# A change to a kernel

A Trainium2 kernel in raw Bass. Each change is traced through the code before it is run; then its result is given, and at the end why.

## The inputs

The reference program's inputs, by name, type and shape:

~~~text
L0_attn_a_x: float32 [2, 1024, 512]
L0_attn_a_w_in: float32 [2560, 512]
L0_attn_a_w_out: float32 [512, 512]
L0_attn_b_Wq1: float32 [512, 512]
L0_attn_b_Wq2: float32 [512, 512]
L0_attn_b_Wk: float32 [512, 512]
L0_attn_b_Wv: float32 [512, 512]
L0_attn_b_Wlam: float32 [512, 16]
L0_attn_b_Wo: float32 [512, 512]
L0_ffn_w_gate_up: float32 [4096, 512]
L0_ffn_w_proj: float32 [512, 2048]
~~~

## The kernel

This version passes the check below. Parts that the changes do not touch are left out, as marked.

~~~python
from contextlib import ExitStack
import concourse.bass as bass
from concourse import mybir
F32 = mybir.dt.float32
F32R = mybir.dt.float32r
BF16 = mybir.dt.bfloat16
F16 = mybir.dt.float16
ALU = mybir.AluOpType
ACT = mybir.ActivationFunctionType
AX = mybir.AxisListType
ds = bass.ds
P = 128
D = 512
NB, S = 2, 1024
NT = NB * S
BLK = 512
NBLK = NT // BLK
TPB = BLK // P
KT = D // P
HEADS, HD = 16, 32
CH = 64
NCH = BLK // CH
HID = 4 * D
MT = HID // P
GROUP = 64
FLOOR = 1e-6
LN_EPS = 1e-5
RMS_EPS = 1.1920928955078125e-07
UP = 1024.0
class Steps:
    def __init__(self, eng, sem, per=0, before=0, turn=0):
        self.eng, self.sem, self.per, self.before, self.turn, self.k = eng, sem, per, before, turn, 0
    def did(self, ins):
        ins.then_inc(self.sem, 1)
        self.k += 1
        return ins
    def value(self):
        return self.before + self.turn * self.per + self.k
    def settle(self):
        self.eng.wait_ge(self.sem, self.value())
class Norm:
    def __init__(self, nc, ctx, tag, core, rows=None):
        sem = lambda n: ctx.enter_context(nc.semaphore(f"{tag}_{n}"))
        sb = lambda n, w, dt=F32: ctx.enter_context(nc.sbuf_tensor(f"{tag}_{n}", [P, w], dt))
        self.core = core
        self.stats_seen = sem("stats_seen")
        self.var_ready, self.root_ready = sem("var_ready"), sem("root_ready")
        self.rows_ready, self.turned, self.high_stored, self.stored = (
            sem("rows_ready"), sem("turned"), sem("high_stored"), sem("stored"))
        self.stats, self.mv = sb("stats", TPB * 6), sb("mv", TPB * 2)
        self.var, self.root, self.inv = sb("var", TPB), sb("root", TPB), sb("inv", TPB)
        self.rows = rows or [sb(f"rows{i}", D) for i in range(2)]
# ... lines 53 to 80 left out
    def half(self, blk, which, t):
        h = self.core["hT16"]
        return h[:, ds(blk * (2 * KT * BLK) + which * KT * BLK, KT * BLK)].rearrange(
            "p (k t) -> p k t", k=KT)[:, :, t * P:(t + 1) * P]
    def bank(self, t):
        return self.core["norm_banks"][t % 2][:, :].rearrange("p (k t) -> p k t", k=KT)
    def act(self, eng, blk, turn, split):
        eng.wait_ge(self.var_ready, turn + 1)
        eng.activation(self.root[:, :], self.var[:, :], ACT.Sqrt).then_inc(self.root_ready, 1)
        for t in range(TPB):
            eng.wait_ge(self.turned, turn * TPB + t + 1)
            if split:
                eng.activation(self.half(blk, 0, t), self.bank(t), ACT.Copy).then_inc(self.high_stored, 1)
            else:
                h = self.core["hT"][:, ds(blk * (KT * BLK), KT * BLK)].rearrange(
                    "p (k t) -> p k t", k=KT)[:, :, t * P:(t + 1) * P]
                eng.activation(h, self.bank(t), ACT.Copy).then_inc(self.stored, 1)
    def pe(self, eng, turn):
        for t in range(TPB):
            eng.wait_ge(self.rows_ready, turn * TPB + t + 1)
            if t >= 2:
                eng.wait_ge(self.stored, turn * TPB + t - 1)
            for k in range(KT):
                last = eng.transpose(self.bank(t)[:, k, :], self.rows[t % 2][:, k * P:(k + 1) * P],
                                     self.core["ident"][:, :])
            last.then_inc(self.turned, 1)
def phase_start(nc, core, x_in):
    with ExitStack() as ctx:
        sem = lambda n: ctx.enter_context(nc.semaphore(n))
# ... lines 110 to 114 left out
        def _(sp):
            for i in range(NBLK):
                sp.dma_start(core["x"][:, i * TPB * D:(i + 1) * TPB * D].rearrange("p (t d) -> p t d", t=TPB),
                             x_in[i * BLK:(i + 1) * BLK, :].rearrange("(t p) d -> p t d", p=P)
                             ).then_inc(loaded[i], 16)
        @block.gpsimd
        def _(pool):
            pool.memset(core["ident"][:, :], 0.0).then_inc(zeroed, 1)
            pool.memset(core["ones"][:, :], 1.0).then_inc(ones_ready, 1)
            pool.memset(core["headones"][:, :], 0.0).then_inc(zeroed, 1)
            pool.memset(core["groupones"][:, :], 0.0).then_inc(zeroed, 1)
            pool.wait_ge(zeroed, 3)
            pool.affine_select(out=core["ident"][:, :], in_=core["ident"][:, :], compare_op=ALU.not_equal,
                               fill=1.0, base=0, pattern=[[-1, P]], channel_multiplier=1).then_inc(const_ready, 1)
        @block.vector
        def _(dve):
# ... lines 131 to 149 left out
        def _(act):
            for i in range(NBLK):
                norm.act(act, i, i, False)
        @block.tensor
        def _(pe):
            pe.wait_ge(const_ready, 1)
            for i in range(NBLK):
                if i:
                    pe.wait_ge(norm.stored, i * TPB)
                norm.pe(pe, i)
COL = {n: i * D for i, n in enumerate(("q", "k", "v", "a", "g"))}
PROJ = ("k", "v", "a", "q", "g")
def phase_gated(nc, core, w_inT, w_outT, w_guT, w_pT):
    with ExitStack() as ctx:
        sem = lambda n: ctx.enter_context(nc.semaphore("a_" + n))
        sb = lambda n, w, dt=F32: ctx.enter_context(nc.sbuf_tensor("a_" + n, [P, w], dt))
# ... lines 166 to 191 left out
        NQ = 3
        QB = KT * NQ
        block = ctx.enter_context(nc.Block())
        W = core["W"]
# ... lines 196 to 214 left out
        def _(pe):
            def output(i):
                pe.wait_ge(wo_loaded, 16)
                pe.wait_ge(y_ready, i * KT + KT)
                for t in range(TPB):
                    if t >= 2:
                        pe.wait_ge(out_added, i * TPB + t - 1)
                    for k in range(KT):
                        last = pe.matmul(bank[6 + t % 2][:, :], yT[:, k * BLK + t * P:k * BLK + (t + 1) * P],
                                         wout[:, k * D:(k + 1) * D], start=(k == 0), stop=(k == KT - 1))
                    last.then_inc(out_done, 1)
            def project(i, first):
                for c in range(KT):
                    for j, name in enumerate(PROJ):
# ... lines 229 to 240 left out
                        if 1 <= j <= NQ:
# ... lines 242 to 244 left out
                            pe.matmul(bank[5][:, :], core["groupones"][:, :], wabs[m % 2][:, :], start=True,
                                      stop=True).then_inc(group_summed, 1)
                        if j == 1 and c == 1 and not first:
                            norm.pe(pe, i - 1)
                        if j == 4:
                            pe.wait_ge(evac, i * (6 * KT) + 4 + 6 * c + 5)
                            pe.wait_ge(rms_root, i * KT + c + 1)
                            pe.matmul(bank[4][:, :], core["headones"][:, :], qq[:, :], start=True,
                                      stop=True).then_inc(rms_summed, 1)
                    if c == 0 and not first:
                        output(i - 1)
            project(0, True)
# ... lines 257 to 262 left out
        def _(act):
# ... lines 264 to 266 left out
            def piece(i, n):
                act.wait_ge(piece_loaded, i * (16 * QB) + 16 * n + 16)
                act.wait_ge(made, i * QB + n + 1)
                act.activation(wb[n % 2][:, :], stage[:, :], ACT.Copy).then_inc(w_cast, 1)
                act.wait_ge(w_cast, i * QB + n + 2)
                act.activation(wabs[n % 2][:, :], wb[n % 2][:, :], ACT.Abs).then_inc(w_abs, 1)
                act.activation(sign[n % 2][:, :], wb[n % 2][:, :], ACT.Sign).then_inc(w_sign, 1)
            def turn(i, first):
                for c in range(KT):
                    def take(j):
                        act.wait_ge(proj_done, i * (5 * KT) + 5 * c + j + 1)
                        return bank[(5 * c + j) % 4][:, :]
# ... lines 279 to 285 left out
                    act.activation(v_sb[c % 2][:, :], src, ACT.Copy).then_inc(evac, 1)
                    if c == 1 and not first:
                        norm.act(act, i - 1, i - 1, True)
                    piece(i, c * NQ + 1)
# ... lines 290 to 330 left out
        def _(dve):
# ... lines 332 to 337 left out
            v.settle()
            def finish(v, i):
                for t in range(TPB):
                    dve.wait_ge(out_done, i * TPB + t + 1)
                    xt = core["x"][:, ds(i * (TPB * D) + t * D, D)]
                    v.did(dve.tensor_tensor(xt, xt, bank[6 + t % 2][:, :], ALU.add))
                    v.settle()
                    dve.sem_inc(out_added, 1)
            def turn(v, i, first):
                did, settle = v.did, v.settle
                def quantise(n):
                    b = n % 2
                    dve.wait_ge(group_summed, i * QB + n + 1)
                    dve.wait_ge(made, i * QB + n + 1)
                    dve.tensor_scalar(sc[b][:, :], bank[5][:, :], 1.0 / GROUP, 1e-8, ALU.mult,
                                      ALU.max).then_inc(scaled, 1)
                    dve.wait_ge(scaled, i * QB + n + 2)
                    dve.scalar_tensor_tensor(hit[b][:, :], sc[b][:, :], 257.0 / 512, wabs[b][:, :],
                                             ALU.mult, ALU.is_lt).then_inc(hits, 1)
                for c in range(KT):
# ... lines 358 to 396 left out
                    settle()
                    if c == 0 and not first:
                        finish(v, i - 1)
                    did(dve.tensor_tensor(yT[:, c * BLK:(c + 1) * BLK], t1[:, :], vc[:, :], ALU.add))
                    settle()
                    dve.sem_inc(tile_used, 1)
                    dve.sem_inc(y_ready, 1)
                    if c == 0 and not first:
                        norm.dve(v, i - 1, i - 1, True)
            pre = v.k
# ... lines 407 to 413 left out
            v = Steps(dve, vec, before=pre + (NBLK - 1) * per)
            finish(v, NBLK - 1)
            norm.dve(v, NBLK - 1, NBLK - 1, True)
def phase_ffn(nc, core, tag, out):
    with ExitStack() as ctx:
        sem = lambda n: ctx.enter_context(nc.semaphore(f"{tag}_{n}"))
        sb = lambda n, w, dt=F32: ctx.enter_context(nc.sbuf_tensor(f"{tag}_{n}", [P, w], dt))
# ... lines 421 to 437 left out
        def _(pe):
# ... lines 439 to 441 left out
            def normalise(j):
                if norm:
                    pe.wait_ge(added, j * TPB + 2 * TPB)
                    norm.pe(pe, j)
            def normalised(j):
                if norm:
                    pe.wait_ge(norm.stored, j * TPB + TPB)
            def up(i, before=None):
                for m in range(MT):
                    g, u = bank[m % 2 * 2], bank[m % 2 * 2 + 1]
                    pe.wait_ge(hidden, i * MT + m + 1)
                    if out is not None and m % 4 == 0:
                        pe.wait_ge(quarter_loaded[m // 4], 32)
                    if m == 1:
# ... lines 456 to 462 left out
                    last.then_inc(made_up, 1)
                    if m == 1 and before is not None:
                        normalise(before)
                if before is not None:
                    normalised(before)
            def sum_squares(i):
                pe.wait_ge(sq_added, i * MT + MT)
                pe.wait_ge(hidden, i * MT + MT + 2)
                pe.matmul(bank[2][:, :], core["ones"][:, :], acc[:, :], start=True, stop=True).then_inc(summed, 1)
            def finish(j, following=None):
                if out is not None:
                    pe.wait_ge(down_loaded, 16)
                for m in range(MT):
                    pe.wait_ge(high, j * MT + m + 1)
                    pe.wait_ge(low, j * MT + m + 1)
                    for t in range(TPB):
                        if m == 0:
                            pe.wait_ge(added, j * TPB + t + 1)
                        for half, src in enumerate((hi, lo)):
                            last = pe.matmul(bank[4 + t][:, :], src[:, m * BLK + t * P:m * BLK + (t + 1) * P],
                                             W[:, KT * 2 * HID + m * D:KT * 2 * HID + (m + 1) * D],
                                             start=(m + half == 0), stop=(m == MT - 1 and half == 1))
                        if m == MT - 1:
                            last.then_inc(down, 1)
                    if m < MT - 1:
                        last.then_inc(halves_read, 1)
                    if m == 1 and following is not None:
                        sum_squares(following)
            up(0)
            sum_squares(0)
            up(1)
            finish(0, following=1)
            with pe.Fori(2, NBLK) as i:
                up(i, before=i - 2)
                finish(i - 1, following=i)
            normalise(NBLK - 2)
            normalised(NBLK - 2)
            finish(NBLK - 1)
            normalise(NBLK - 1)
        def square(act, i, m):
            act.wait_ge(hidden, i * MT + m + 3)
            act.wait_ge(sq_added, i * MT + m - 1) if m >= 2 else None
            act.activation(sq[m % 2][:, :], h[:, m * BLK:(m + 1) * BLK], ACT.Square).then_inc(squared, 1)
# ... lines 506 to 508 left out
            def gate(i, m):
                act.wait_ge(made_up, i * MT + m + 1)
                act.wait_ge(hidden, i * MT + m + 1)
                act.activation(sg[m % 2][:, :], bank[m % 2 * 2][:, :], ACT.Silu,
                               scale=1.0 / UP).then_inc(gated, 1)
            def root(i):
                act.wait_ge(summed, i + 1)
                act.activation(rinv[:, :], bank[2][:, :], ACT.Sqrt, bias=core["eps_up"][:, 0:1],
                               scale=1.0 / (HID * UP * UP)).then_inc(rooted, 1)
            def high_half(i, m):
                act.wait_ge(scaled, i * MT + m + 1)
                if m < MT - 1:
                    act.wait_ge(halves_read, i * (MT - 1) + m + 1)
                else:
                    act.wait_ge(down, i * TPB + TPB)
                act.activation(hi[:, m * BLK:(m + 1) * BLK], h[:, m * BLK:(m + 1) * BLK],
                               ACT.Copy).then_inc(high, 1)
# ... lines 526 to 556 left out
        def _(dve):
            dve.sem_inc(added, TPB)
            def finish(v, j):
                for t in range(TPB):
                    dve.wait_ge(down, j * TPB + TPB + t + 1)
                    xt = core["x"][:, ds(j * (TPB * D) + t * D, D)]
                    v.did(dve.scalar_tensor_tensor(xt, bank[4 + t][:, :], 1.0 / UP, xt, ALU.mult, ALU.add))
                    v.settle()
                    dve.sem_inc(added, 1)
                if norm:
                    norm.dve(v, j, j, False)
            def add_square(i, m):
                dve.wait_ge(squared, i * MT + m + 1)
                if m == 0:
                    dve.tensor_copy(acc[:, :], sq[0][:, :]).then_inc(sq_added, 1)
                else:
                    dve.wait_ge(sq_added, i * MT + m)
                    dve.tensor_tensor(acc[:, :], acc[:, :], sq[m % 2][:, :], ALU.add).then_inc(sq_added, 1)
            def gated_unit(i, m):
                dve.wait_ge(gated, i * MT + m + 1)
                dve.scalar_tensor_tensor(h[:, m * BLK:(m + 1) * BLK], bank[m % 2 * 2 + 1][:, :], 1.0 / UP,
                                         sg[m % 2][:, :], ALU.mult, ALU.mult).then_inc(hidden, 1)
            def invert(v, i):
                dve.wait_ge(rooted, i + 2)
                v.did(dve.reciprocal(rinv[:, :], rinv[:, :]))
                v.settle()
            def scale(i, m):
                hm = h[:, m * BLK:(m + 1) * BLK]
                dve.tensor_tensor(hm, hm, rinv[:, :], ALU.mult).then_inc(scaled, 1)
            def low_half(i, m):
                a, b = m * BLK, (m + 1) * BLK
                dve.wait_ge(high, i * MT + m + 1)
                dve.tensor_tensor(lo[:, a:b], h[:, a:b], hi[:, a:b], ALU.subtract).then_inc(low, 1)
            def halves(v, i):
                invert(v, i)
                for m in range(MT + 1):
                    if m < MT:
                        scale(i, m)
                    if m:
                        low_half(i, m - 1)
            def hidden_units(i):
                for m in range(MT):
                    gated_unit(i, m)
                    if m:
                        add_square(i, m - 1)
                add_square(i, MT - 1)
# ... lines 603 to 615 left out
            halves(v, 1)
            finish(v, 0)
            pre, per = v.k, 1 + TPB + (2 * TPB + 2 if norm else 0)
            with dve.Fori(2, NBLK) as i:
                v = Steps(dve, vec, per=per, before=pre - 2 * per, turn=i)
                hidden_units(i)
                halves(v, i)
                finish(v, i - 1)
                assert v.k == v.per, v.k
            v = Steps(dve, vec, before=pre + (NBLK - 2) * per)
            finish(v, NBLK - 1)
        gu = W[:, 0:KT * 2 * HID].rearrange("p (k n) -> p k n", k=KT)
        gu_dram = core["W_dram"][:, 0:KT * 2 * HID].rearrange("p (k n) -> p k n", k=KT)
        if out is None:
            @block.sync
            def _(sp):
                sp.dma_start(core["W_dram"], W[:, :]).then_inc(stored, 16)
                sp.wait_ge(stored, 16)
        else:
            @block.sync
            def _(sp):
                for q in range(4):
                    for part in range(2):
                        cols = slice(part * HID + q * D, part * HID + (q + 1) * D)
                        sp.dma_start(gu[:, :, cols], gu_dram[:, :, cols]).then_inc(quarter_loaded[q], 16)
                sp.dma_start(W[:, KT * 2 * HID:], core["W_dram"][:, KT * 2 * HID:]).then_inc(down_loaded, 16)
                with sp.Fori(0, NBLK) as i:
                    sp.wait_ge(added, i * TPB + 2 * TPB)
                    sp.dma_start(out[ds(i * BLK, BLK), :].rearrange("(t p) d -> p t d", p=P),
                                 core["x"][:, ds(i * (TPB * D), TPB * D)].rearrange("p (t d) -> p t d", t=TPB)
                                 ).then_inc(stored, 16)
                sp.wait_ge(stored, 16 * NBLK)
CQ = S // BLK
QT = S // P
HPT = P // HD
HT = HEADS // HPT
SCALE = 1.0 / HD ** 0.5
TURNS = NB * HT
UNITS = 2 * TURNS
STEPS = [(c, kt) for c in range(CQ) for kt in range(TPB * (c + 1))]
NS = len(STEPS)
ROW_SLOTS = [[(0, 0)], [(1, 0)], [(3, 0), (4, 1)], [(4, 0), (5, 1)], [(2, 0)], [(5, 0)],
             [(6, 1)], [(6, 0)], [(7, 0)], [(7, 1)], [], []]
ROWS = [row for slot in ROW_SLOTS for row in slot]
NR = len(ROWS)
assert NR == NS
HEAD_AT = [0, 2, 1, 3]
CHUNK_LAST = [max(s for s in range(NS) if STEPS[s][0] == c) for c in range(CQ)]
def step_width(s):
    c, kt = STEPS[s]
    return max(kt * P - c * BLK, 0)
def prologue_jobs():
    return [("k", 0, 0), ("k", 0, 1), ("q", 0, 0, 0), ("q", 0, 0, 1),
            ("lam", 0), ("lam", 1), ("lam", 2), ("lam", 3), ("v", 0, 0), ("v", 0, 1), ("q", 0, 1, 0),
            ("neg", 0), ("q", 0, 1, 1)]
PROLOGUE_BANKS = [0, 1, 2, 3] + [7, 6] * 5
PROLOGUE_AFTER_ROW = {1: 4, 3: 5, 5: 6, 7: 7, 9: 8, 11: 9}
def slot_jobs(u, i):
    r, w = divmod(u, 2)
    more, jobs = r + 1 < TURNS, []
    pair = r // 2 + 1
    if i == 1 and u:
        jobs.append(("den", u - 1, 1))
    if i == 5:
        jobs.append(("den", u, 0))
    if w == 0:
        if more:
            if i == 0:
                jobs.append(("k", r + 1, 0))
            if i == 2:
                jobs.append(("k", r + 1, 1))
            if i == 3:
                jobs.append(("q", r + 1, 0, 0))
            if i == 6:
                jobs.append(("q", r + 1, 0, 1))
        if r == 0 and i in (1, 4):
            jobs.append(("v", 0, 2 + i // 4))
        if r and i in (7, 8, 9, 11):
            jobs.append(("out", r - 1, {7: 4, 8: 5, 9: 6, 11: 7}[i]))
    else:
        if more and i in (0, 2):
            jobs.append(("q", r + 1, 1, i // 2))
        if pair < TURNS // 2 and i in (3, 6):
            jobs.append(("v", pair, 2 * (r % 2) + i // 6))
        if i in (9, 11):
            jobs += [("out", r, 0)] if i == 9 else [("out", r, 2), ("out", r, 3)]
        if i == 10:
            jobs.append(("out", r, 1))
    if i == 10 and u + 1 < UNITS:
        jobs.append(("neg", u + 1))
    if u in NORM_UNITS and i in NORM_SLOTS:
        jobs.append(("norm", NORM_UNITS.index(u), NORM_SLOTS.index(i)))
    return jobs
NORM_UNITS = [UNITS - 2, UNITS - 1]
NORM_SLOTS = [2, 3, 4, 6]
EPILOGUE = [("den", UNITS - 1, 1)] + [("out", TURNS - 1, t) for t in range(TPB, QT)]
EPILOGUE_BANKS = [7, 0, 1, 2, 3]
JOBS = prologue_jobs() + [j for u in range(UNITS) for i in range(NS) for j in slot_jobs(u, i)] + EPILOGUE
JOB_BANK = (PROLOGUE_BANKS[:len(prologue_jobs())] + [7] * (len(JOBS) - len(prologue_jobs()) - len(EPILOGUE))
            + EPILOGUE_BANKS)
NTH = {job: n for n, job in enumerate(JOBS)}
assert len(NTH) == len(JOBS)
ON_DVE = [job[0] in ("out", "norm") for job in JOBS]
FREED_BY_DVE = [sum(ON_DVE[:n + 1]) for n in range(len(JOBS))]
FREED_BY_ACT = [n + 1 - FREED_BY_DVE[n] for n in range(len(JOBS))]
LAST_ON_BANK = [max([m for m in range(n) if JOB_BANK[m] == JOB_BANK[n]], default=None) for n in range(len(JOBS))]
PAIR_USES = [("row", 0, n, a) for n in range(NR) for a in range(2)]
# ... lines 723 to 730 left out
PAIR_NTH = {use: n for n, use in enumerate(PAIR_USES)}
def summed_by(u, s):
    return sum(1 for t in range(NS) if STEPS[t][1]) * u + sum(1 for t in range(s + 1) if STEPS[t][1])
def phase_attention(nc, core, wq1, wq2, wk, wv, wlam, wo):
    with ExitStack() as ctx:
        sem = lambda n: ctx.enter_context(nc.semaphore("b_" + n))
        sb = lambda n, w, dt=F32: ctx.enter_context(nc.sbuf_tensor("b_" + n, [P, w], dt))
# ... lines 738 to 755 left out
        lam_dram = nc.dram_tensor("lam_rows", [HEADS, NT], F32).ap()
# ... lines 757 to 774 left out
        def strip(tile, j, lo, hi):
            return tile[j * HD:(j + 1) * HD, lo:hi]
        def heads(tile):
            return tile[:, :].rearrange("p (j q) -> p j q", j=HPT)
        def pair_banks(use):
            at = PAIR_NTH[use] % 3 * 2
            return core["psum"][:, at * BLK:(at + 2) * BLK].rearrange("p (j q) -> p j q", j=2)
        def held(u, s):
            c, kt = STEPS[s]
            if kt == 0:
                return heads(total[(u * CQ + c) % 2])
            return heads(prob[(summed_by(u, s) - 1) % 2])
        @block.sync
        def _(sp):
            def by_rows(w, h):
                return w.rearrange("(k p) n -> p k n", p=P)[:, :, h * P:(h + 1) * P]
            def key_weights(r):
                sp.dma_start(wk_sl[r % 2][:, :].rearrange("p (k n) -> p k n", k=KT),
                             by_rows(wk, r % HT)).then_inc(wk_loaded[r % 2], 16)
            def query_weights(r, w):
                dst = wq_sl[w][r % 2][:, :].rearrange("p (k n) -> p k n", k=KT)
                src = by_rows((wq1, wq2)[w], r % HT)
                for j in range(HPT):
                    sp.dma_start(dst[:, :, j * HD:(j + 1) * HD],
                                 src[:, :, HEAD_AT[j] * HD:(HEAD_AT[j] + 1) * HD]).then_inc(wq_loaded[w][r % 2], 16)
            def out_weights(r):
                sp.dma_start(wo_sl[r % 2][:, :], wo[r % HT * P:(r % HT + 1) * P, :]).then_inc(
                    wo_loaded[r % 2], 16)
            key_weights(0)
            query_weights(0, 0)
            sp.dma_start(lam_all[:, :].rearrange("p (k n) -> p k n", k=KT),
                         wlam.rearrange("(k p) n -> p k n", p=P)).then_inc(lam_loaded, 16)
            sp.dma_start(wv_all[:, :].rearrange("p (k n) -> p k n", k=KT),
                         wv.rearrange("(k p) n -> p k n", p=P)).then_inc(wv_loaded, 16)
            query_weights(0, 1)
            key_weights(1)
            query_weights(1, 0)
            query_weights(1, 1)
            out_weights(0)
            out_weights(1)
            for b in range(NB):
                sp.wait_ge(fill_copied, FREED_BY_ACT[NTH[("lam", b * CQ + CQ - 1)]])
                sp.dma_start(lam_dram[:, b * S:(b + 1) * S], yT[b][0:HEADS, :]).then_inc(lam_kept, 16)
            sp.wait_ge(lam_kept, 16 * NB)
            for r in range(TURNS):
                if r + 2 < TURNS:
                    sp.wait_ge(filled, NTH[("q", r, 1, 1)] + 1)
                    key_weights(r + 2)
                    for w in range(2):
                        query_weights(r + 2, w)
                if r:
                    sp.wait_ge(y_ready, 4 * r)
                b, h = divmod(r, HT)
                for hh in range(HPT):
                    sp.dma_start(lamT[hh * HD:(hh + 1) * HD, :],
                                 lam_dram[h * HPT + hh:h * HPT + hh + 1, b * S:(b + 1) * S].to_broadcast([HD, S])
                                 ).then_inc(lamT_loaded, 16)
                if 2 <= r + 1 < TURNS:
                    sp.wait_ge(fill_added, FREED_BY_DVE[NTH[("out", r - 1, QT - 1)]])
                    out_weights(r + 1)
        @block.tensor
        def _(pe):
            def free(n):
                m = LAST_ON_BANK[n]
                if m is not None:
                    if ON_DVE[m]:
                        pe.wait_ge(fill_added, FREED_BY_DVE[m])
                    else:
                        pe.wait_ge(fill_copied, FREED_BY_ACT[m])
            def project(weights, r, c, to):
                blk = r // HT * CQ + c
                for k in range(KT):
                    last = pe.matmul(to, weights[:, k * P:(k + 1) * P],
                                     hT[:, (blk * KT + k) * BLK:(blk * KT + k + 1) * BLK],
                                     start=(k == 0), stop=(k == KT - 1))
                return last
            def fill(job):
                n, kind = NTH[job], job[0]
                to = bank[JOB_BANK[n]]
                free(n)
                if kind == "k":
                    _, r, c = job
                    pe.wait_ge(wk_loaded[r % 2], 16 * (r // 2 + 1))
                    last = project(wk_sl[r % 2], r, c, to)
                elif kind == "q":
                    _, r, w, c = job
                    pe.wait_ge(wq_loaded[w][r % 2], 16 * HPT * (r // 2 + 1))
                    last = project(wq_sl[w][r % 2], r, c, to)
                elif kind == "lam":
                    pe.wait_ge(lam_loaded, 16)
                    for k in range(KT):
                        at = (job[1] * KT + k) * BLK
                        last = pe.matmul(to[0:HEADS, :], lam_all[:, k * HEADS:(k + 1) * HEADS], hT[:, at:at + BLK],
                                         start=(k == 0), stop=(k == KT - 1))
                elif kind == "v":
                    _, pair, part = job
                    b, h = divmod(2 * pair, HT)
                    pe.wait_ge(wv_loaded, 16)
                    for t in (2 * part, 2 * part + 1):
                        for k in range(KT):
                            at = ((b * CQ + t // TPB) * KT + k) * BLK + t % TPB * P
                            last = pe.matmul(to[:, t % 2 * 2 * P:(t % 2 + 1) * 2 * P], hT[:, at:at + P],
                                             wv_all[:, k * D + h * P:k * D + (h + 2) * P],
                                             start=(k == 0), stop=(k == KT - 1))
                elif kind == "den":
                    _, u, c = job
                    pe.wait_ge(summed, summed_by(u, CHUNK_LAST[c]))
                    for j in range(HPT):
                        rows = slice(HEAD_AT[j] * HD, (HEAD_AT[j] + 1) * HD)
                        last = pe.matmul(to[rows, :], core["ones"][:, 0:HD], heads(total[(u * CQ + c) % 2])[:, j],
                                         start=True, stop=True)
                elif kind == "neg":
                    pe.wait_ge(neg_ready, job[1] + 1)
                    last = pe.transpose(to[:, 0:P], neg2[:, :], core["ident"][:, :])
                elif kind == "out":
                    _, r, t = job
                    if t == 0:
                        pe.wait_ge(wo_loaded[r % 2], 16 * (r // 2 + 1))
                    pe.wait_ge(y_ready, 4 * r + 3 + t // TPB)
                    last = pe.matmul(to, yT[r % 2][:, t * P:(t + 1) * P], wo_sl[r % 2][:, :], start=True, stop=True)
                else:
                    _, blk, t = job
                    pe.wait_ge(turn_ready, blk * TPB + t + 1)
                    for k in range(KT):
                        last = pe.transpose(to[:, k * P:(k + 1) * P], early_rows[t % 2][:, k * P:(k + 1) * P],
                                            core["ident"][:, :])
                last.then_inc(filled, 1)
            def take_pair(use):
                n = PAIR_NTH[use]
                if n >= 3:
                    kind, u, s, a = PAIR_USES[n - 3]
                    if kind == "row":
                        pe.wait_ge(row_max, (u * NR + s) * 2 + a + 1)
                    else:
                        pe.wait_ge(exped, (u * NS + s) * 2 + a + 1)
                return pair_banks(use)
            def row(u, n):
                qt, kc = ROWS[n]
                r, w = divmod(u, 2)
                if n == 0:
                    pe.wait_ge(fill_copied, FREED_BY_ACT[NTH[("q", r, w, CQ - 1)]])
                hi = min((kc + 1) * BLK, (qt + 1) * P)
                width, diagonal = hi - kc * BLK, kc == qt // TPB
                to = [take_pair(("row", u, n, a)) for a in range(2)]
                for j in range(HPT):
                    last = pe.matmul(to[j // 2][:, j % 2, 0:width], strip(qT[w][r % 2], j, qt * P, (qt + 1) * P),
                                     strip(kT[w][r % 2], j, kc * BLK, hi), start=True, stop=not diagonal)
                    if j % 2 and not diagonal:
                        last.then_inc(row_done, 1)
                if diagonal:
                    for j in range(HPT):
                        last = pe.matmul(to[j // 2][:, j % 2, width - P:width], later_key[:, :], ident_b[:, :],
                                         start=False, stop=True)
                        if j % 2:
                            last.then_inc(row_done, 1)
            def scores(u, s):
                c, kt = STEPS[s]
                r, w = divmod(u, 2)
                off, diagonal = step_width(s), kt >= TPB * c
                to = [take_pair(("score", u, s, a)) for a in range(2)]
                for j in range(HPT):
                    pe.matmul(to[j // 2][:, j % 2, off:BLK], strip(kT[w][r % 2], j, kt * P, (kt + 1) * P),
                              strip(qT[w][r % 2], j, c * BLK + off, (c + 1) * BLK), start=True, stop=False)
                if kt == 0:
                    pe.wait_ge(bias_ready, u * CQ + c + 1)
                for j in range(HPT):
                    rows = slice(j * HD, (j + 1) * HD)
                    last = pe.matmul(to[j // 2][:, j % 2, off:BLK], ones_b[rows, :],
                                     bias[u % 2][rows, c * BLK + off:(c + 1) * BLK],
                                     start=False, stop=not diagonal)
                    if j % 2 and not diagonal:
                        last.then_inc(scored, 1)
                if diagonal:
                    for j in range(HPT):
                        last = pe.matmul(to[j // 2][:, j % 2, off:off + P], ident_b[:, :], later_key[:, :],
                                         start=False, stop=True)
                        if j % 2:
                            last.then_inc(scored, 1)
            def weigh(u, s):
                c, kt = STEPS[s]
                r, w = divmod(u, 2)
                off = step_width(s)
                first, final = kt == 0, s == CHUNK_LAST[c]
                if first and u * CQ + c:
                    pe.wait_ge(y_copied, u * CQ + c)
                if first and c == 0 and u == 0:
                    pe.wait_ge(fill_copied, FREED_BY_ACT[NTH[("q", 0, 1, 0)]])
                if first and c == 0 and w == 0 and r % 2 == 0:
                    pe.wait_ge(fill_copied, FREED_BY_ACT[NTH[("v", r // 2, 1)]])
                if first and c == 1 and w == 0 and r == 0:
                    pe.wait_ge(fill_copied, FREED_BY_ACT[NTH[("v", 0, 3)]])
                elif first and c == 0 and w == 0 and r % 2 == 0 and r:
                    pe.wait_ge(fill_copied, FREED_BY_ACT[NTH[("v", r // 2, 3)]])
                for j in range(HPT):
                    pe.wait_ge(exped, (u * NS + s) * 2 + j // 2 + 1)
                    at = kt * 2 * P + r % 2 * P + (w * 2 + j % 2) * HD
                    last = pe.matmul(bank[6][HEAD_AT[j] * HD:(HEAD_AT[j] + 1) * HD, off:BLK],
                                     v_rows[r // 2 % 2][:, at:at + HD], held(u, s)[:, j, off:BLK],
                                     start=first, stop=final)
                last.then_inc(weighed, 1)
            start = prologue_jobs()
            for job in start[0:4]:
                fill(job)
            pe.wait_ge(const_ready, 1)
            for n in range(NR):
                row(0, n)
                if n in PROLOGUE_AFTER_ROW:
                    fill(start[PROLOGUE_AFTER_ROW[n]])
            for job in start[10:]:
                fill(job)
            for u in range(UNITS):
                n = 0
                for i in range(NS):
                    scores(u, i)
                    if u * NS + i:
                        weigh(*divmod(u * NS + i - 1, NS))
                    if u + 1 < UNITS:
                        for _ in ROW_SLOTS[i]:
                            row(u + 1, n)
                            n += 1
                    for job in slot_jobs(u, i):
                        fill(job)
            weigh(UNITS - 1, NS - 1)
            for job in EPILOGUE:
                fill(job)
            pe.wait_ge(y_copied, UNITS * CQ)
            pe.wait_ge(fill_copied, FREED_BY_ACT[-1])
            for turn in range(CQ):
                norm.pe(pe, turn)
                pe.wait_ge(norm.stored, turn * TPB + TPB)
        @block.scalar
        def _(act):
            def copy_out(job):
                n, kind = NTH[job], job[0]
                src = bank[JOB_BANK[n]]
                if ON_DVE[n]:
                    if kind == "norm":
                        act.wait_ge(filled, n + 1)
                        act.activation(norm.half(job[1], 0, job[2]), src.rearrange("p (k t) -> p k t", k=KT),
                                       ACT.Copy).then_inc(high_kept, 1)
                    return
                act.wait_ge(filled, n + 1)
                if kind == "k":
                    _, r, c = job
                    half, cols = P // 2, slice(c * BLK, (c + 1) * BLK)
                    for w in range(2):
                        own = slice(w * half, (w + 1) * half)
                        other = slice((1 - w) * half, (2 - w) * half)
                        act.activation(kT[w][r % 2][own, cols], src[own, :], ACT.Copy)
                        last = act.activation(kT[w][r % 2][other, cols], src[own, :], ACT.Copy)
                elif kind == "q":
                    _, r, w, c = job
                    last = act.activation(qT[w][r % 2][:, c * BLK:(c + 1) * BLK], src, ACT.Copy)
                elif kind == "lam":
                    b, c = divmod(job[1], CQ)
                    last = act.activation(yT[b][0:HEADS, c * BLK:(c + 1) * BLK], src[0:HEADS, :], ACT.Sigmoid)
                elif kind == "v":
                    _, pair, part = job
                    last = act.activation(v_rows[pair % 2][:, part * 4 * P:(part + 1) * 4 * P], src, ACT.Copy)
                elif kind == "den":
                    _, u, c = job
                    k = u * CQ + c
                    if k >= 2:
                        act.wait_ge(y_ready, k - 1)
                    last = act.activation(rden[k % 2][:, :], src, ACT.Copy)
                else:
                    if job[1]:
                        act.wait_ge(bias_ready, job[1] * CQ)
                    last = act.activation(negT[:, :], src[:, 0:P], ACT.Copy)
                last.then_inc(fill_copied, 1)
            def weigh_out(u, c):
                k = u * CQ + c
                act.wait_ge(weighed, u * NS + CHUNK_LAST[c] + 1)
                if k >= 2:
                    act.wait_ge(y_ready, k - 1)
                act.activation(y_part[k % 2][:, :], bank[6][:, :], ACT.Copy).then_inc(y_copied, 1)
            def exps(u, s):
                c, kt = STEPS[s]
                off, g = step_width(s), u * NS + s
                if kt == 0:
                    if u:
                        act.wait_ge(filled, NTH[("den", u - 1, c)] + 1)
                elif summed_by(u, s) > 2:
                    act.wait_ge(summed, summed_by(u, s) - 2)
                    act.wait_ge(weighed, g - 1)
                for a in range(2):
                    act.wait_ge(scored, 2 * g + a + 1)
                    act.activation(held(u, s)[:, 2 * a:2 * a + 2, off:BLK], pair_banks(("score", u, s, a))[:, :, off:BLK],
                                   ACT.Exp, scale=SCALE).then_inc(exped, 1)
            for job in prologue_jobs():
                copy_out(job)
            for u in range(UNITS):
                for i in range(NS):
                    exps(u, i)
                    if i == 0 and u:
                        weigh_out(u - 1, 1)
                    if i == CHUNK_LAST[0] + 1:
                        weigh_out(u, 0)
                    if u == NORM_UNITS[0] and i == 0:
                        act.wait_ge(early_var, 1)
                        act.activation(e_root[:, :], e_var[:, :], ACT.Sqrt).then_inc(early_root, 1)
                    for job in slot_jobs(u, i):
                        copy_out(job)
            weigh_out(UNITS - 1, 1)
            for job in EPILOGUE:
                copy_out(job)
            for turn in range(CQ):
                norm.act(act, CQ + turn, turn, True)
        @block.gpsimd
        def _(pool):
            pool.memset(mask[:, :], 0.0).then_inc(pconst, 1)
            pool.wait_ge(pconst, 1)
            pool.affine_select(out=mask[:, :], in_=mask[:, :], compare_op=ALU.is_ge,
                               fill=-3e38, base=0, pattern=[[1, P]], channel_multiplier=-1).then_inc(pconst, 1)
            def spread(u):
                pool.wait_ge(fill_copied, FREED_BY_ACT[NTH[("neg", u)]])
                for c in range(CQ):
                    pool.tensor_tensor(
                        bias[u % 2][:, c * BLK:(c + 1) * BLK].rearrange("p (t q) -> p t q", t=TPB),
                        negT[:, :].unsqueeze(1).to_broadcast([P, TPB, P]),
                        select[:, c * TPB:(c + 1) * TPB].unsqueeze(2).to_broadcast([P, TPB, P]),
                        ALU.mult).then_inc(bias_ready, 1)
            def add_up(u, s):
                c, kt = STEPS[s]
                off, g, n = step_width(s), u * NS + s, summed_by(u, s)
                pool.wait_ge(exped, 2 * g + 2)
                if kt == 1:
                    pool.wait_ge(weighed, g)
                if n > 1:
                    pool.wait_ge(summed, n - 1)
                acc = heads(total[(u * CQ + c) % 2])[:, :, off:BLK]
                pool.tensor_tensor(acc, acc, held(u, s)[:, :, off:BLK], ALU.add).then_inc(summed, 1)
            pool.wait_ge(const_ready, 1)
            spread(0)
            for u in range(UNITS):
                for s in range(NS):
                    if STEPS[s][1]:
                        add_up(u, s)
                    if s == NS - 2 and u + 1 < UNITS:
                        spread(u + 1)
        @block.vector
        def _(dve):
            v = Steps(dve, vec)
            v.did(dve.memset(ones_b[:, :], 1.0))
            v.did(dve.memset(neg2[:, :], 0.0))
            for i in range(2):
                v.did(dve.memset(maxima[i][:, :], -3e38))
            dve.wait_ge(pconst, 2)
            v.did(dve.tensor_copy(later_key[:, :], mask[:, :]))
            v.did(dve.tensor_copy(ident_b[:, :], core["ident"][:, :]))
            v.did(dve.tensor_reduce(select[:, :], core["ident"][:, :].rearrange("p (g q) -> p q g", q=QT),
                                    AX.X, ALU.add))
            v.settle()
            dve.sem_inc(const_ready, 1)
            def row(u, n):
                qt, kc = ROWS[n]
                width = min(BLK, (qt + 1) * P - kc * BLK)
                for a in range(2):
                    dve.wait_ge(row_done, (u * NR + n) * 2 + a + 1)
                    dve.tensor_reduce(
                        maxima[u % 2][:, :].rearrange("p (h q c) -> p h q c", h=HPT, q=QT)[:, 2 * a:2 * a + 2, qt, kc],
                        pair_banks(("row", u, n, a))[:, :, 0:width], AX.X, ALU.max).then_inc(row_max, 1)
            def negate(u):
                dve.wait_ge(row_max, (u + 1) * 2 * NR)
                if u:
                    dve.wait_ge(filled, NTH[("neg", u - 1)] + 1)
                part_of = neg2[:, :].rearrange("p (h n q) -> p n h q", h=HPT, n=4)
                r_of = rounded[:, :].rearrange("p (h q) -> p h q", h=HPT)
                v.did(dve.tensor_reduce(part_of[:, 0], maxima[u % 2][:, :].rearrange(
                    "p (h q c) -> p h q c", h=HPT, q=QT), AX.X, ALU.max, negate=True))
                v.settle()
                for n in range(2):
                    v.did(dve.tensor_copy(r_of, part_of[:, n]))
                    v.settle()
                    v.did(dve.tensor_tensor(part_of[:, n + 1], part_of[:, n], r_of, ALU.subtract))
                    v.settle()
                dve.sem_inc(neg_ready, 1)
            def invert(u, c, half):
                k = u * CQ + c
                if half == 0:
                    dve.wait_ge(fill_copied, FREED_BY_ACT[NTH[("den", u, c)]])
                for q in (2 * half, 2 * half + 1):
                    cols = slice(q * P, (q + 1) * P)
                    v.did(dve.reciprocal(rden[k % 2][:, cols], rden[k % 2][:, cols]))
            def take(u, c):
                k, (r, w) = u * CQ + c, divmod(u, 2)
                part, yc = y_part[k % 2][:, :], yT[r % 2][:, c * BLK:(c + 1) * BLK]
                dve.wait_ge(y_copied, k + 1)
                if u == 0:
                    dve.wait_ge(lam_kept, 16 * NB)
                if w and c == 0:
                    dve.wait_ge(lamT_loaded, 16 * HPT * (r + 1))
                v.settle()
                v.did(dve.tensor_tensor(part if w else yc, part, rden[k % 2][:, :], ALU.mult))
                v.settle()
                if w:
                    v.did(dve.tensor_tensor(part, part, lamT[:, c * BLK:(c + 1) * BLK], ALU.mult))
                    v.settle()
                    v.did(dve.tensor_tensor(yc, yc, part, ALU.subtract))
                    v.settle()
                dve.sem_inc(y_ready, 1)
            def finish(job):
                n, kind = NTH[job], job[0]
                src = bank[JOB_BANK[n]]
                if kind == "out":
                    _, r, t = job
                    b, h = divmod(r, HT)
                    if h:
                        dve.wait_ge(fill_added, FREED_BY_DVE[NTH[("out", r - 1, t)]])
                    dve.wait_ge(filled, n + 1)
                    xt = x[:, (b * QT + t) * D:(b * QT + t + 1) * D]
                    dve.tensor_tensor(xt, xt, src, ALU.add).then_inc(fill_added, 1)
                else:
                    _, blk, t = job
                    dve.wait_ge(high_kept, blk * TPB + t + 1)
                    dve.tensor_tensor(norm.half(blk, 1, t), src.rearrange("p (k t) -> p k t", k=KT),
                                      norm.half(blk, 0, t), ALU.subtract).then_inc(fill_added, 1)
            def early_stats(part):
                if part == 0:
                    dve.wait_ge(fill_added, FREED_BY_DVE[NTH[("out", HT - 1, QT - 1)]])
                for t in (2 * part, 2 * part + 1):
                    v.did(dve.bn_stats(e_stats[:, 6 * t:6 * t + 6], x[:, t * D:(t + 1) * D]))
                if part == QT // 2 - 1:
                    v.settle()
                    for t in range(QT):
                        v.did(dve.bn_aggr(e_mv[:, 2 * t:2 * t + 2], e_stats[:, 6 * t:6 * t + 6]))
                    v.settle()
                    v.did(dve.tensor_scalar(e_var[:, :], e_mv[:, 1:2 * QT:2], LN_EPS, 1.0 / (UP * UP),
                                            ALU.add, ALU.mult))
                    v.settle()
                    dve.sem_inc(early_var, 1)
            def early_turn(blk, t):
                n = blk * TPB + t
                if n == 0:
                    dve.wait_ge(early_root, 1)
                    v.did(dve.reciprocal(e_inv[:, :], e_root[:, :]))
                    v.settle()
                if n >= 2:
                    dve.wait_ge(filled, NTH[("norm", *divmod(n - 2, TPB))] + 1)
                dve.tensor_scalar(early_rows[t % 2][:, :], x[:, n * D:(n + 1) * D], e_mv[:, 2 * n:2 * n + 1],
                                  e_inv[:, n:n + 1], ALU.subtract, ALU.mult).then_inc(turn_ready, 1)
            for n in range(NR):
                row(0, n)
            negate(0)
            for u in range(UNITS):
                n = 0
                for i in range(NS):
                    if i == NS - 2 and u + 1 < UNITS:
                        negate(u + 1)
                    if u + 1 < UNITS:
                        for _ in ROW_SLOTS[i]:
                            row(u + 1, n)
                            n += 1
                    if i in (2, 3) and u:
                        invert(u - 1, 1, i - 2)
                    if i == 4 and u:
                        take(u - 1, 1)
                    if i in (6, 7):
                        invert(u, 0, i - 6)
                    if i == 8:
                        take(u, 0)
                    if u == NORM_UNITS[0] - 1 and 4 <= i < 4 + QT // 2:
                        early_stats(i - 4)
                    if u in NORM_UNITS and i in NORM_SLOTS:
                        early_turn(NORM_UNITS.index(u), NORM_SLOTS.index(i))
                    for job in slot_jobs(u, i):
                        if ON_DVE[NTH[job]]:
                            finish(job)
            for half in range(2):
                invert(UNITS - 1, 1, half)
            take(UNITS - 1, 1)
            for job in EPILOGUE:
                if ON_DVE[NTH[job]]:
                    finish(job)
            dve.wait_ge(fill_added, FREED_BY_DVE[-1])
            nper = 10
            for turn in range(CQ):
                nv = Steps(dve, nvec, per=nper, turn=turn)
                norm.dve(nv, CQ + turn, turn, True)
def build(nc, x, w_inT, w_outT, wq1, wq2, wk, wv, wlam, wo, w_guT, w_pT, out, upto=4):
    nc.disable_value_cache = True
    with ExitStack() as ctx:
        sb = lambda n, w, dt=F32: ctx.enter_context(nc.sbuf_tensor(n, [P, w], dt))
        core = {
            "x": sb("x", NT // P * D), "hT": sb("hT", KT * NT),
            "ident": sb("ident", P), "ones": sb("ones", P), "headones": sb("headones", P),
            "groupones": sb("groupones", P, BF16),
            "two": sb("two", 1), "eps": sb("eps", 1), "eps_up": sb("eps_up", 1), "keep": sb("keep", NBLK),
        }
        core["hT16"] = core["hT"][:, :].bitcast(F16)
        core["psum"] = ctx.enter_context(nc.psum_tensor("psum", [P, 8 * BLK], F32))
        core["banks"] = [core["psum"][:, i * BLK:(i + 1) * BLK] for i in range(8)]
        core["norm_banks"] = core["banks"][6:8]
        phase_start(nc, core, x)
        wide = [P, KT * 2 * HID + MT * D]
        core["W_dram"] = nc.dram_tensor("ternary", wide, BF16).ap()
        if upto >= 1:
            with nc.sbuf_tensor("W", wide, BF16) as core["W"]:
                phase_gated(nc, core, w_inT, w_outT, w_guT, w_pT)
                if upto >= 2:
                    phase_ffn(nc, core, "f1", None)
        if upto >= 3:
            phase_attention(nc, core, wq1, wq2, wk, wv, wlam, wo)
        if upto >= 4:
            with nc.sbuf_tensor("W2", wide, BF16) as core["W"]:
                phase_ffn(nc, core, "f2", out)
        else:
            with nc.semaphore("dbg") as s, nc.Block() as block:
                @block.sync
                def _(sp):
                    sp.dma_start(out[:, :].rearrange("(t p) d -> p t d", p=P),
                                 core["x"][:, :].rearrange("p (t d) -> p t d", t=NT // P)).then_inc(s, 16)
                    sp.wait_ge(s, 16)
def layout(inputs):
    import numpy as _np
    a = {n: _np.asarray(v) for n, v in inputs.items()}
    turn = lambda w: _np.ascontiguousarray(w.T)
    by_turn = lambda w: _np.ascontiguousarray(
        w.reshape(D, 2, HT, P // 2).transpose(0, 2, 1, 3).reshape(D, D))
    return {
        "in_x": _np.ascontiguousarray(a["L0_attn_a_x"].reshape(NT, D)),
        "in_w_inT": turn(a["L0_attn_a_w_in"]), "in_w_outT": turn(a["L0_attn_a_w_out"]),
        "in_wq1": a["L0_attn_b_Wq1"], "in_wq2": a["L0_attn_b_Wq2"], "in_wk": by_turn(a["L0_attn_b_Wk"]),
        "in_wv": by_turn(a["L0_attn_b_Wv"]), "in_wlam": a["L0_attn_b_Wlam"], "in_wo": a["L0_attn_b_Wo"],
        "in_w_guT": turn(a["L0_ffn_w_gate_up"]), "in_w_pT": turn(a["L0_ffn_w_proj"]),
    }
def kernel(**inputs):
    import numpy as _np
    import concourse.bacc as _bacc
    from concourse import mybir as _mybir
    from concourse.bass_utils import run_bass_kernel_spmd as _run
    nc = _bacc.Bacc("TRN2", target_bir_lowering=False, num_devices=1)
    arrays = {n: _np.ascontiguousarray(v) for n, v in layout(inputs).items()}
    args = [nc.dram_tensor(n, v.shape, _mybir.dt.from_np(v.dtype), kind="ExternalInput").ap()
            for n, v in arrays.items()]
    out = nc.dram_tensor("out", (NT, D), F32, kind="ExternalOutput").ap()
    build(nc, *args, out)
    r = _run(nc, [arrays], core_ids=[0])
    return r.results[0]["out"].reshape(NB, S, D)
~~~

## The check

Each version is built for the chip and then run in the instruction-level simulator with its race detector on. The run must end, and the outputs must be finite and agree with the reference within bounds. A version can fail by a data race, a semaphore race, a deadlock, NaN or inf, wrong values, a read of memory that it has not written, or a refusal by the build. The simulator fills memory that was never written with NaN and refuses most reads of bytes that still belong to an earlier tile. The race detector takes semaphore waits and drains, with what follows from them, as order. Queue order serves between TensorE's matmuls and transposes, except in the row-tile case below; on another engine it does not order a compute instruction's write after an earlier compute instruction's read, whatever the distance. It also counts as data races, when nothing orders them, two engines on one PSUM bank and 32-partition quadrant, reads included; two matmuls from different row tiles of one tiling mode into one bank and quadrant; and two Pool instructions in which different Q7 cores both read or both write the same 16 partitions, the cores being counted from each operand's start partition. A wait on an engine's compute instruction covers its earlier compute instructions. Most reads of SBUF or PSUM bytes last written under another tensor's name are refused, padding included.

## Change 1, to the kernel above

~~~diff
--- before.py
+++ after.py
@@ -988,11 +988,15 @@
                     scores(u, i)
                     if u * NS + i:
                         weigh(*divmod(u * NS + i - 1, NS))
+                    late = [job for job in slot_jobs(u, i) if job[0] == "neg"]
+                    for job in slot_jobs(u, i):
+                        if job not in late:
+                            fill(job)
                     if u + 1 < UNITS:
                         for _ in ROW_SLOTS[i]:
                             row(u + 1, n)
                             n += 1
-                    for job in slot_jobs(u, i):
+                    for job in late:
                         fill(job)
             weigh(UNITS - 1, NS - 1)
             for job in EPILOGUE:
@@ -1221,6 +1225,11 @@
                 for i in range(NS):
                     if i == NS - 2 and u + 1 < UNITS:
                         negate(u + 1)
+                    if u in NORM_UNITS and i in NORM_SLOTS:
+                        early_turn(NORM_UNITS.index(u), NORM_SLOTS.index(i))
+                    for job in slot_jobs(u, i):
+                        if ON_DVE[NTH[job]]:
+                            finish(job)
                     if u + 1 < UNITS:
                         for _ in ROW_SLOTS[i]:
                             row(u + 1, n)
@@ -1235,11 +1244,6 @@
                         take(u, 0)
                     if u == NORM_UNITS[0] - 1 and 4 <= i < 4 + QT // 2:
                         early_stats(i - 4)
-                    if u in NORM_UNITS and i in NORM_SLOTS:
-                        early_turn(NORM_UNITS.index(u), NORM_SLOTS.index(i))
-                    for job in slot_jobs(u, i):
-                        if ON_DVE[NTH[job]]:
-                            finish(job)
             for half in range(2):
                 invert(UNITS - 1, 1, half)
             take(UNITS - 1, 1)
~~~

### Trace

1. Hunks, in order.
 - PE unit loop: `late` picks the `neg` jobs. Every other job of slot i is filled before `row(u + 1, n)`, and `neg` stays after the rows. Touched: bank 7 fills, `filled`, pair banks 0-5, `row_done`.
 - DVE loop, added: `early_turn` and the `finish` loop go after `negate` and before the rows. Touched: `turn_ready`, `fill_added`, `early_rows`, x, hT16, bank 7.
 - DVE loop, removed: the same two blocks at the slot's end, after `invert`, `take` and `early_stats`. Their internal waits move with them.

2. Do fills still come in JOBS order, as `filled, n + 1` needs? `neg` exists only at i = 10. There `slot_jobs` gives `("out", r, 1)` (odd units) and then `neg`; `norm` follows `neg` in the list but uses slots 2, 3, 4, 6. So splitting off `neg` swaps no two jobs. Rows per slot are 1,1,2,2,1,1,1,1,1,1,0,0, twelve in all, so slots 10 and 11 have no rows and PE is unchanged there. FREED_BY_ACT and FREED_BY_DVE stay exact.

3. Do pair banks change turn? Fills in the unit loop use bank 7, and pairs use banks 0-5. Scores, then rows, keep their relative order, so `PAIR_NTH` and the waits in `take_pair` still name the same predecessors. Bank 6 in `weigh` is untouched. Row-tile matmuls meet no fill in a bank.

4. Could a fill ahead of a row wait on that row? First unit, slot 0: scores(0,0), k(1,0), then row(1,0). The fill waits for bank 7 and `wk_loaded[1]`. ACT copies k after exps(0,0), whose scores were already issued. Slot 1 adds v(0,2); its bank 7 is freed by the k copy. `den(u,0)` at slot 5 waits on Pool's sum through step 3, which needs exps and weights from earlier slots. `den(u-1,1)` at slot 1 needs Pool's last add of the previous unit; the spread before it waits on `neg` from slot 10. None needs row(u+1) of the same slot.

5. Does `finish` now precede the `take` that feeds its fill? For u = 2r, out(r-1,4) at slot 7 waits `y_ready` 4r, which take(2r-1,1) gives at slot 4. For u = 2r+1, out(r,0) at slot 9 waits 4r+3, given by take(u,0) at slot 8. Slot 8 of an even unit has out(r-1,5), still satisfied by 4r; the postponed take(2r,0) writes the other yT parity. Slot 11 of an odd unit has out(r,2), out(r,3): PE frees bank 7 for the second through the first finish, and DVE runs them in that order. That pair closes.

6. Do norm slots deadlock? UNITS = 16. u = 14, i = 2: `early_turn` waits `early_root`; ACT gives it at i = 0 after `early_var` from u = 13, slots 4-7. DVE raises `turn_ready` to 1, PE transposes before row(15,2), ACT raises `high_kept`, and DVE finishes. ACT first passes exps(14,2), whose scores precede the fill. Only then do both sides do two rows; the four pair uses in a ring of three need `row_max`, and DVE has by then reached `row`.

7. Slot 4 is the tightest, since take(13,1) is now after finish. ACT must pass weigh_out(14,0), k = 28, waiting `y_ready` 27, reached by take(13,0) at u = 13 slot 8. exps(14,4) waits for den(13,1), filled in slot 1. `weigh(14,3)` is issued before the norm fill. At slot 5 den(14,0) also asks 27. None needs take(13,1), which would give 28. Last trip, u = 15, slot 6: n = 7 waits norm n = 5, filled in slot 3.

8. Does reordering drop a WAR cover? `early_rows[t % 2]` is guarded by `filled` of n-2. Bank 7 is read by ACT, then by DVE through `high_kept`, and PE rewrites after `fill_added`. x updates carry `fill_added` for the earlier head's tile. kT and qT copies go to parity r+1, whose readers, unit 2r-1 or earlier, precede the fill on PE, and ACT waits `filled`. hT blocks 0 and 1 are batch 0, whose projections end before r = 4. `v` counts run sequentially, and `settle` still follows the reciprocal. The storage behind `early_rows` is in omitted lines, so no verdict rests on it.

9. `negate(u+1)` at slot 10 needs all twelve rows' `row_max`; the last came in slot 9. It still precedes out(r,1)'s finish, as before. lamT's SP load waits `y_ready` 4r from slot 4 and serves take(2r+1,0) at slot 8, so postponing `take` inside a slot closes no loop.

10. Forecast: no cycle or lost order was found. The riskiest move is the norm finish ahead of take(13,1) in slot 4; `act.wait_ge(y_ready, k - 1)` with value 27 closes it. A pass is expected.

Verdict before the run: it passes the check (chance of passing: 91 in 100).

### Result

The version passed the check. It also gave the right result on a Trainium2 chip.

## Why change 1 passed

A near version deadlocked:

~~~text
DeadlockException: Deadlock detected!
simulate(): machine quiescent with 26 timeline(s) still parked — deadlock:
  core 0 I-10028: parked on SemWait { wait: SyncWait { sync_type: semaphore, id: 200, ant_name: Some("b_y_ready"), wait_mode: sem_ge_imm, wait_value: Some(28), wait_reg: None }, receive_overhead_ns: 0 }
  core 0 I-16068: parked on SemWait { wait: SyncWait { sync_type: semaphore, id: 201, ant_name: Some("b_turn_ready"), wait_mode: sem_ge_imm, wait_value: Some(1), wait_reg: None }, receive_overhead_ns: 29 }
[cut]
~~~

From that version to this one:

~~~diff
--- before.py
+++ after.py
@@ -1226,4 +1226,9 @@
                     if i == NS - 2 and u + 1 < UNITS:
                         negate(u + 1)
+                    if u in NORM_UNITS and i in NORM_SLOTS:
+                        early_turn(NORM_UNITS.index(u), NORM_SLOTS.index(i))
+                    for job in slot_jobs(u, i):
+                        if ON_DVE[NTH[job]]:
+                            finish(job)
                     if u + 1 < UNITS:
                         for _ in ROW_SLOTS[i]:
@@ -1240,9 +1245,4 @@
                     if u == NORM_UNITS[0] - 1 and 4 <= i < 4 + QT // 2:
                         early_stats(i - 4)
-                    if u in NORM_UNITS and i in NORM_SLOTS:
-                        early_turn(NORM_UNITS.index(u), NORM_SLOTS.index(i))
-                    for job in slot_jobs(u, i):
-                        if ON_DVE[NTH[job]]:
-                            finish(job)
             for half in range(2):
                 invert(UNITS - 1, 1, half)
~~~

The easiest break is u = 14, slot 2. PE now issues `fill(job)` for norm (0, 0) before `row(u + 1, n)`, and that fill needs `pe.wait_ge(turn_ready, blk * TPB + t + 1)`, value 1. The version holds because DVE calls `early_turn(NORM_UNITS.index(u), NORM_SLOTS.index(i))` ahead of its own rows, so it raises `turn_ready` before it waits for `row_done` of row(15, 2).

The near version kept that call after the rows. DVE waited for a row that PE had not issued, and PE waited for `turn_ready` 1. The message shows I-16068 parked on `b_turn_ready` with value 1, likely PE. I-10028, parked on `b_y_ready` with 28, is likely the sync queue's `sp.wait_ge(y_ready, 4 * r)` at r = 7. Value 28 comes from take(13, 1) in slot 4, which DVE never reached.

The kernel before the change ran rows first on both engines, which protected the late `early_turn` there.

The deciding rule comes from the code: on each in-order queue, a signal must not stand behind a wait that the signal's consumer must satisfy later. The message confirms the cycle.

The trace in hindsight. The forecast was right. Step 6 decided it: "DVE raises `turn_ready` to 1, PE transposes before row(15,2)" follows both queues through the slot where the near version stopped. Step 7 correctly recounts 27 from take(13, 0) and 28 from take(13, 1), so the postponed `take` blocks no norm finish in slot 4. Step 8 left the storage behind `early_rows` open because its lines are left out; the simulator pass reported no race there. Step 10 named the `take` order as the riskiest move, whereas the near run shows the placement of `early_turn` against the rows to be what the pair of queues depends on; step 6 had already closed that.

To carry over. When work on one engine's queue is moved ahead of other work, check at the first slot holding both that the engine feeding it also issues its signal before waiting on the work now postponed. Here that is `turn_ready` against `row_done` at u = 14, slot 2.
